# A change to a kernel

A Trainium2 kernel in raw Bass. Each change is traced through the code before it is run; then its result is given, and at the end why.

## The inputs

From the reference program:

~~~python
kernel_name = 'mk_gnn_ffn_d1_gnn_r8_c30e21'
~~~

The reference program's inputs, by name, type and shape:

~~~text
x: float32 [6250, 256]
src: int32 [200000]
dst: int32 [200000]
L0_gnn_W: float32 [256, 256]
L0_gnn_b: float32 [256]
L0_ffn_W_gat: float32 [256, 16]
L0_ffn_att_src: float32 [4, 4]
L0_ffn_att_dst: float32 [4, 4]
L0_ffn_b_gat: float32 [16]
L0_ffn_ln_gamma: float32 [16]
L0_ffn_ln_beta: float32 [16]
L0_ffn_W1: float32 [4, 256, 512]
L0_ffn_b1: float32 [4, 512]
L0_ffn_W2: float32 [4, 512, 256]
L0_ffn_b2: float32 [4, 256]
L0_ffn_edge_index: int32 [2, 131072]
~~~

## The kernel

This version passes the check below. Parts that the changes do not touch are left out, as marked.

~~~python
from contextlib import ExitStack, contextmanager
import numpy as np
import concourse.bass as bass
from concourse import mybir
F32 = mybir.dt.float32
F16 = mybir.dt.float16
I32 = mybir.dt.int32
ALU = mybir.AluOpType
ACT = mybir.ActivationFunctionType
AX = mybir.AxisListType
RED = bass.bass_isa.ReduceOp
ds = bass.ds
P = 128
D = 256
EPS = 1e-5
CH = 16
GROUP = CH * P
AGW = D + 1
TAB_SCALE = 1024.0
HEADS, NX = 4, 4
HX = HEADS * NX
XSCALE = 1024.0
LO = 512
NJ = LO // P
BC = 8
ROWW = HEADS + HEADS * (1 + NX)
VAL = HEADS * (1 + NX)
LEVEL = 8.0
DEN_SCALE = 4096.0
FULL = 16384.0
BIG = 1e30
HID = 512
class Chain:
    def __init__(self, eng, sem):
        self.eng, self.sem, self.base, self.n = eng, sem, 0, 0
    def link(self, *instructions):
        self.mark(*instructions)
        self.catch()
    def mark(self, *instructions):
        instructions[-1].then_inc(self.sem, 1)
        self.n += 1
    def catch(self):
        self.eng.wait_ge(self.sem, self.base + self.n)
    @contextmanager
    def loop(self, count, steps):
        base, n = self.base, self.n
        with self.eng.Fori(0, count) as i:
            self.base, self.n = i * steps + (base + n), 0
            yield i
            assert self.n == steps, (self.n, steps)
        self.base, self.n = base, n + count * steps
def gnn_moe(nc, x, src, dst, W, b, W_gat, att_src, att_dst, b_gat, ln_g, ln_b, W1, b1, W2, b2, edges, out):
    N = x.shape[0]
    NT = -(-N // P)
    LAST = N - (NT - 1) * P
    NE = src.shape[0]
    NG = -(-NE // GROUP)
    TAIL = NE - (NG - 1) * GROUP
    NA = edges.shape[1]
    NB = NA // (BC * P)
    NHI = -(-N // LO)
    NTP = NHI * NJ
    HIV = NHI * VAL
    NE_X = W1.shape[0]
    PADN = NT * P - 1
    LOB_LEVEL = 16 * (NB // 2 + 1)
    ROWS_LEVEL = 16 * BC * NB // 2
    BT = 7
    assert NT % BT == 0 and NG % 2 == 0 and NB % 2 == 0 and NA % (BC * P) == 0
    NI = NG // 2
    WSTEP = 2 * NE_X * HID // NI
    WIDE = 2 * NE_X * HID - (NI - 1) * WSTEP
    LAG = 1
    BATCHES = ((0, 4), (4, 3))
    table = nc.dram_tensor("ln_table", (NT * P, 2 * D), F16, kind="Internal").ap()
    lo_rows = nc.dram_tensor("lo_rows", (NB + 2, BC * P), F16, kind="Internal").ap()
    atable = nc.dram_tensor("att_table", (NTP * P, ROWW), F32, kind="Internal").ap()
    with ExitStack() as ctx:
        def sb(name, shape, dt, where=ctx):
            return where.enter_context(nc.sbuf_tensor(name, shape, dt))
        def sem(name):
            return ctx.enter_context(nc.semaphore(name))
        X = sb("X", [P, (NT + 1) * D], F32)
        AG = sb("AG", [P, (NT + 1) * AGW], F32)
        identf = sb("identf", [P, P], F32)
        H = sb("H", [P, NTP, HX], F32)
        acc = sb("acc", [P, NTP, VAL], F32)
        sc = sb("sc", [P, 16], F32)
        g0 = ExitStack()
        lohi = sb("lohi", [P, NB + 1, 2, BC], F32, g0)
        asrc_idx = sb("asrc_idx", [P, NB + 2, BC], I32, g0)
        g0_end = nc.sbuf_base
        g0.close()
        A16 = sb("A16", [P, NTP, HX], F32)
        B16 = sb("B16", [P, NTP, HX], F32)
        m1 = sb("m1", [P, NTP], F32)
        m2 = sb("m2", [P, NTP], F32)
        m3 = sb("m3", [P, NTP], F32)
        scr4 = sb("scr4", [P, NTP, NX], F32)
        rank = sb("rank", [P, NTP, NX], F32)
        cmp = sb("cmp", [P, NTP], F32)
        pick = sb("pick", [P, NTP, NX], F32)
        s1 = sb("s1", [P, NTP], F32)
        s2 = sb("s2", [P, NTP], F32)
        dexp = sb("dexp", [P, NTP], F32)
        assert nc.sbuf_base < g0_end
        rest_of_edges = sb("rest_of_edges", [P, g0_end - nc.sbuf_base], mybir.dt.uint8)
        iota_lo = sb("iota_lo", [P, LO], F16)
        minus_node = sb("minus_node", [P, NJ], F32)
        consts = sb("consts", [P, 8], F32)
        W_sb = sb("W_sb", [P, 2, D], F32)
        WT = sb("WT", [P, 2, D], F32)
# ... lines 113 to 123 left out
        g1 = ExitStack()
        ring = sb("ring", [P, 2 * CH, 2 * D + 2], F16, g1)
        OH = sb("OH", [P, CH, 2 * P], F16, g1)
        drel_all = sb("drel_all", [P, NG * CH], F32, g1)
        sidx_all = sb("sidx_all", [P, (NG + 2) * CH], I32, g1)
        drelw = sb("drelw", [P, CH], F32, g1)
        sstage = sb("sstage", [P, 2 * CH], I32, g1)
        info = sb("info", [1, 4 * NG], I32, g1)
        cols = sb("cols", [P, 16], I32, g1)
# ... lines 133 to 145 left out
        dgs = sb("dgs", [P, 4], F32, g1)
        ready = sb("ready", [1, 8, NG // 2 + 2], F32, g1)
        turn = sb("turn", [1, NG // 2 + 3], I32, g1)
        W_see = sb("W_see", [P, 2, WIDE], F32, g1)
        b1_see = sb("b1_see", [NE_X * HID // P, P], F32, g1)
# ... lines 151 to 153 left out
        S = sb("S", [P, 2, BC, LO], F16, g3)
        lob = sb("lob", [P, 2, BC * P], F16, g3)
        ST = sb("ST", [P, 2, NJ, BC * P], F16, g3)
        Hm = sb("Hm", [P, BC, HIV], F16, g3)
        M = sb("M", [P, 2, BC, 2 * HIV], F16, g3)
# ... lines 159 to 173 left out
        AS = sb("AS", [P, NTP, HEADS], F32, g3)
        AD = sb("AD", [P, NTP, HEADS], F32, g3)
        ADs = sb("ADs", [P, NTP, HEADS], F32, g3)
        NTB = sb("NTB", [P, NTP, ROWW], F32, g3)
# ... lines 178 to 188 left out
        SF = S[:, :, :, :].rearrange("p a r n -> p (a r n)").bitcast(F32)
        L = SF[:, 0:NTP * VAL].rearrange("p (t f) -> p t f", f=VAL)
# ... lines 191 to 209 left out
        PS = ctx.enter_context(nc.psum_tensor("PS", [P, 8, 512], F32))
# ... lines 211 to 251 left out
        y_ready = sem("y_ready")
# ... lines 253 to 282 left out
        agg_done = sem("agg_done")
# ... lines 284 to 302 left out
        dve_go = sem("dve_go")
        gate_steps = sem("gate_steps")
        sp_go = sem("sp_go")
        away_ready = sem("away_ready")
        rows_used = sem("rows_used")
        loh_ready = sem("loh_ready")
        lo_stored = sem("lo_stored")
        lob_in = [sem(f"lob_in{h}") for h in range(2)]
        turned_kept = sem("turned_kept")
        lo_hot_ready = sem("lo_hot_ready")
        spread_ready = sem("spread_ready")
        rows_in = [sem(f"rows_in{h}") for h in range(2)]
        arows_in = [sem(f"arows_in{h}") for h in range(2)]
        LEVEL_SEMS = [away_ready, rows_used, turned_kept, lo_hot_ready, spread_ready, estaged, att_go, turned, lev_ready, e_ready, w_ready, self_e, self_w, mg_ready, mg_exp, level_done, ad_done, acc_done, sums_ready, level_steps]
        block = ctx.enter_context(nc.Block())
        x_t = x[0:(NT - 1) * P, :].rearrange("(t p) d -> p t d", p=P)
        out_t = out[0:(NT - 1) * P, :].rearrange("(t p) d -> p t d", p=P)
        X3 = X[:, :].rearrange("p (t d) -> p t d", d=D)
        AG3 = AG[:, :].rearrange("p (t n) -> p t n", n=AGW)
        AGh = AG[:, :].bitcast(F16).rearrange("p (t n) -> p t n", n=2 * AGW)
        PSF = PS[:, :, :].rearrange("p a b -> p (a b)")
        YT, PROD, XNT, HOUT = 2 * 512, 3 * 512, 4 * 512, 5 * 512
        def left_over(eng):
            return (eng.value_load(turn[0:1, NI + 1:NI + 2], min_val=0, max_val=NT - 1),
                    eng.value_load(turn[0:1, NI + 2:NI + 3], min_val=1, max_val=NT))
        def tile_of(eng, j):
            return eng.value_load(turn[0:1, ds(j, 1)], min_val=0, max_val=NT)
        def nth_left(done, u):
            return nc.s_assert_within(done + u, 0, NT - 1, skip_runtime_bounds_check_because="done and left are NT together")
        def x_of(tile):
            return X[:, ds(tile * D, D)]
        table_t = table.rearrange("(t p) w -> p t w", p=P)
        atable_t = atable.rearrange("(t p) w -> p t w", p=P)
        AGf = AG[:, :]
        en = AGf[:, 0:2 * BC * P].bitcast(I32)
        eni = AGf[:, 2 * BC * P:4 * BC * P].bitcast(I32)
        ef = AGf[:, 4 * BC * P:7 * BC * P]
        E1 = BC * P
        EDGES_END = 7 * BC * P + BC * P // 2
        loh = AGf[:, 7 * BC * P:7 * BC * P + BC * P // 2].bitcast(F16)
        def w_chunk(c):
            if c < 4:
                k, e = c // 2, c % 2 * 2
                return W1h[:, 0, k, e:e + 2, :], W1h[:, 1, k, e:e + 2, :], wstage1[:, k, e:e + 2, :], 0
            return W2h[:, 0, c - 4, :, :], W2h[:, 1, c - 4, :, :], wstage2[:, c - 4, :, :], 1
        def bcast(dram_row, n):
            return dram_row.to_broadcast([P, n])
        def flat(a):
            return a.rearrange("(a n) -> a n", a=1)
        @block.sync
        def _(sp):
            sp.wait_ge(pads_set, 2)
            for nat_t, e in ((srcn, src), (dstn, dst)):
                sp.dma_start(nat_t[0:NG - 1, :], e[0:(NG - 1) * GROUP].rearrange("(g e) -> g e", e=GROUP)).then_inc(edges_loaded, 16)
                sp.dma_start(nat_t[NG - 1:NG, 0:TAIL], flat(e[(NG - 1) * GROUP:NE])).then_inc(edges_loaded, 16)
            sp.dma_start(X3[0:LAST, NT - 1, :], x[(NT - 1) * P:N, :]).then_inc(x_loaded, 16)
            for a in range(4):
                q = (NT - 1) // 4
                sp.dma_start(X3[:, a * q:(a + 1) * q, :], x_t[:, a * q:(a + 1) * q, :]).then_inc(x_loaded, 16)
            for a in range(2):
                sp.dma_start(en[:, a * E1:(a + 1) * E1], edges[a:a + 1, :].rearrange("a (q e) -> (a q) e", e=E1)).then_inc(edges2_loaded, 16)
# ... lines 364 to 369 left out
            with sp.Fori(0, NT // BT) as i:
                for h, (k0, nk) in enumerate(BATCHES):
                    sp.wait_ge(lo_ready, i * 2 + (h + 1))
                    sp.dma_start(table_t[:, ds(i * BT + k0, nk), :], tstage[:, k0:k0 + nk, :]).then_inc(table_stored, 16)
                sp.wait_ge(table_stored, i * 32 + 32)
                sp.sem_inc(tslot_free, 1)
# ... lines 376 to 382 left out
            with sp.Fori(0, NI) as i:
                sp.wait_ge(see_free, i + 1)
                for a, flat_w in enumerate((W1_flat, W2_flat)):
                    sp.dma_start(W_see[:, a, :], flat_w[:, ds(i * WSTEP, WIDE)]).then_inc(see_loaded, 16)
            sp.wait_ge(ext_reduced, 1)
            sp.wait_ge(nlev_ready, 1)
            levels = sp.value_load(nlev[0:1, 0:1], min_val=1, max_val=1 << 17)
            with sp.Fori(0, levels) as lv:
                sp.dma_start(lob[:, 0, :], bcast(lo_rows[0:1, :], BC * P)).then_inc(lob_in[0], 16)
# ... lines 392 to 394 left out
                with sp.Fori(0, NB // 2) as i:
                    for h in range(2):
                        sp.wait_ge(away_ready, i * 2 + (h + 1))
                        sp.dma_start(lob[:, h, :], bcast(lo_rows[ds(i * 2 + (h + 2), 1), :], BC * P)).then_inc(lob_in[h], 16)
                for h in range(2):
                    sp.wait_ge(lob_in[h], lv * LOB_LEVEL + LOB_LEVEL)
# ... lines 401 to 411 left out
            with sp.Fori(0, NT // NJ) as i:
                sp.wait_ge(o_used, i * 4 + 6)
                sp.dma_start(out_t[:, ds(i * NJ, NJ), :], X3[:, ds(i * NJ, NJ), :]).then_inc(stored, 16)
            sp.wait_ge(o_used, (NT // NJ) * 4 + 6)
            sp.dma_start(out[(NT - 1) * P:N, :], X3[0:LAST, NT - 1, :]).then_inc(stored, 16)
            sp.wait_ge(stored, 16 * (NT // NJ + 1))
        @block.gpsimd
        def _(pool):
# ... lines 420 to 428 left out
            with pool.Fori(0, NG // 2) as i:
                for h in range(2):
                    pool.wait_ge(staged, i * 2 + (h + 1))
                    pool.sem_inc(pool_go, 1)
                    pool.wait_ge(table_stored, 32 * (NT // BT))
                    for k in range(h * CH, (h + 1) * CH):
                        pool.indirect_dma_start(ring[:, k, 0:2 * D], None, table,
                                                bass.IndirectOffsetOnAxis(ap=sstage[:, k:k + 1], axis=0)).then_inc(rows_in[h], 16)
# ... lines 437 to 440 left out
            pool.wait_ge(nlev_ready, 1)
            levels = pool.value_load(nlev[0:1, 0:1], min_val=1, max_val=1 << 17)
            with pool.Fori(0, levels) as lv:
                pool.wait_ge(atable_stored, lv * 16 + 16)
# ... lines 445 to 459 left out
        def _(act):
            act.wait_ge(pads_set, 2)
            with act.Fori(0, NT // BT) as i:
# ... lines 463 to 465 left out
                for h, (k0, nk) in enumerate(BATCHES):
# ... lines 467 to 470 left out
                    for k in range(k0, k0 + nk):
                        last = nc.scalar.activation(tstage[:, k, D:2 * D], X3[:, ds(i * BT + k, 1), :].rearrange("p a d -> p (a d)"), ACT.Identity,
                                                    bias=shift[:, k:k + 1], scale=rstd[:, k:k + 1])
                    last.then_inc(hi_ready, 1)
            act.wait_ge(idx_ready, 1)
            def stage(i, h):
                before = act.value_load(info[0:1, ds(i * 2 + (NG + 2 + h), 1)], min_val=0, max_val=32 * NG)
                act.wait_ge(win_done, before + 1)
                act.wait_ge(idx_ready, 1)
                nc.scalar.copy(sstage[:, h * CH:(h + 1) * CH], sidx_all[:, ds((i * 2 + h) * CH, CH)]).then_inc(staged, 1)
            def mean(j, tile):
                act.wait_ge(scales_ready, j + 1)
                act.wait_ge(idx_ready, 1)
                nc.scalar.activation(y[:, :], AG[:, ds(tile * AGW, D)], ACT.Copy, scale=dgs[:, 2:3]).then_inc(y_ready, 1)
            def keep_yT(j):
                act.wait_ge(yT_turned, j + 1)
                nc.scalar.copy(yT[:, :, :].rearrange("p a n -> p (a n)"), PSF[:, YT:YT + D]).then_inc(yT_ready, 1)
            def deviation(j):
                act.wait_ge(node_stats, j + 1)
                nc.scalar.activation(std[:, 0:1], mv[:, 0, 1:2], ACT.Sqrt, bias=consts[:, 1:2], scale=XSCALE ** -2).then_inc(node_std, 1)
            def keep_xT(j):
                act.wait_ge(xn_turned, j + 1)
                nc.scalar.copy(xT[:, :, :].rearrange("p a n -> p (a n)"), PSF[:, XNT:XNT + D]).then_inc(xT_ready, 1)
            def keep_high(tile):
                nc.scalar.copy(AGh[:, ds(tile, 1), 0:D].rearrange("p a n -> p (a n)"), PSF[:, XNT:XNT + D]).then_inc(xh_kept, 1)
            stage(0, 0)
            stage(0, 1)
            mean(0, NT)
            keep_yT(0)
            deviation(0)
            with act.Fori(0, NI) as i:
                before, now = tile_of(act, i), tile_of(act, i + 1)
                stage(i + 1, 0)
                mean(i + 1, now)
                keep_xT(i)
                keep_yT(i + 1)
                keep_high(before)
                stage(i + 1, 1)
                deviation(i + 1)
            keep_xT(NI)
            keep_high(tile_of(act, NI))
            done, left = left_over(act)
            with act.Fori(0, left) as u:
                j, tile = u + (NI + 1), nth_left(done, u)
                mean(j, tile)
                keep_yT(j)
                deviation(j)
                keep_xT(j)
                keep_high(tile)
            act.wait_ge(nlev_ready, 1)
            levels = act.value_load(nlev[0:1, 0:1], min_val=1, max_val=1 << 17)
            with act.Fori(0, levels) as lv:
                def stage_rows(q, h):
                    nc.scalar.copy(istage[:, h * BC:(h + 1) * BC],
                                   asrc_idx[:, ds(q, 1), :].rearrange("p a r -> p (a r)")).then_inc(estaged, 1)
                def one_hot_columns(h):
                    for j in range(NJ):
                        last = nc.scalar.activation(ST[:, h, j, :], lob[:, h, :], ACT.Abs, bias=minus_node[:, j:j + 1])
                    last.then_inc(away_ready, 1)
                def cut(h):
                    flat_st = ST[:, h, :, :].rearrange("p j e -> p (j e)")
                    nc.scalar.activation(flat_st, flat_st, ACT.Relu, bias=1.0, scale=-1.0).then_inc(turned_kept, 1)
# ... lines 533 to 570 left out
            def hidden(base, w):
                for e in range(NE_X):
                    act.wait_ge(o_mm, base * 4 + (e + 1))
                    for c in range(HID // P + 1):
                        if c < HID // P:
                            act.wait_ge(h_mm, base * 16 + (e * 4 + c + 1))
                            act.wait_ge(hid_ready, base * 16 + (e * 4 + c + 1))
                            nc.scalar.activation(hh32[:, c, 0:w], PS[:, c, 0:w], ACT.Gelu,
                                                 bias=b1T[:, e * 4 + c:e * 4 + c + 1], scale=esc[:, 2:3]).then_inc(hid32_ready, 1)
                        if c > 0:
                            act.wait_ge(hid32_ready, base * 16 + (e * 4 + c))
                            nc.scalar.activation(hh[:, e % 2, 0, c - 1, 0:w], hh32[:, c - 1, 0:w], ACT.Copy, scale=esc[:, 3:4]).then_inc(hi_hid, 1)
# ... lines 583 to 586 left out
        def _(pe):
# ... lines 588 to 610 left out
            def turn_y(j):
                pe.wait_ge(y_ready, j + 1)
                for a in range(2):
                    last = nc.tensor.transpose(PSF[:, YT + a * P:YT + (a + 1) * P], y[:, a * P:(a + 1) * P], identf[:, :])
                last.then_inc(yT_turned, 1)
            def through_W(j):
                pe.wait_ge(yT_ready, j + 1)
                for a in range(2):
                    last = nc.tensor.matmul(PSF[:, PROD:PROD + D], yT[:, a, :], WT[:, a, :], start=(a == 0), stop=(a == 1))
                last.then_inc(mm_done, 1)
            def turn_xn(j):
                pe.wait_ge(xn_ready, j + 1)
                for a in range(2):
                    last = nc.tensor.transpose(PSF[:, XNT + a * P:XNT + (a + 1) * P], xnb[:, a * P:(a + 1) * P], identf[:, :])
                last.then_inc(xn_turned, 1)
            def h_product(j):
                pe.wait_ge(xT_ready, j + 1)
                for a in range(2):
                    last = nc.tensor.matmul(PSF[:, HOUT:HOUT + HX], xT[:, a, :], Wg[:, a, :], start=(a == 0), stop=(a == 1))
                last.then_inc(h_done, 1)
            turn_y(0)
            through_W(0)
            with pe.Fori(0, NG // 2) as i:
                for h in range(2):
                    w0 = pe.value_load(info[0:1, ds(i * 2 + (NG + 3 + h), 1)], min_val=0, max_val=32 * NG)
                    w1 = pe.value_load(info[0:1, ds(i * 2 + (NG + 4 + h), 1)], min_val=1, max_val=32 * NG)
                    pe.wait_ge(rows_in[h], i * (16 * CH) + 16 * CH)
                    pe.sem_inc(pe_go, 1)
                    with pe.Fori(w0, w1) as v:
                        pe.wait_ge(agg_done, v + 1)
                        pe.wait_ge(oh_ready, v + 1)
                        for k in range(CH):
                            for t in range(2):
                                oh = OH[:, k, t * P:(t + 1) * P]
                                nc.tensor.matmul(PS[:, t, 0:AGW], oh, ring[:, h * CH + k, D:2 * D + 1], start=(k == 0), stop=False, skip_group_check=True)
                                last = nc.tensor.matmul(PS[:, t, 0:D], oh, ring[:, h * CH + k, 0:D], start=False, stop=(k == CH - 1), skip_group_check=True)
                        last.then_inc(win_done, 1)
                    if h == 0:
# ... lines 649 to 661 left out
            pe.wait_ge(nlev_ready, 1)
            levels = pe.value_load(nlev[0:1, 0:1], min_val=1, max_val=1 << 17)
            with pe.Fori(0, levels) as lv:
                def look_up(h):
                    for r in range(BC):
                        for j in range(NJ):
                            for part in range(2):
                                last = nc.tensor.matmul(PS[:, 4 + h, r * NHI * HEADS:(r + 1) * NHI * HEADS], ST[:, h, j, r * P:(r + 1) * P],
                                                        Tad[:, part, j, :, :].rearrange("p a b -> p (a b)"),
                                                        start=(j == 0 and part == 0), stop=(j == NJ - 1 and part == 1))
                    last.then_inc(ad_done, 1)
                def add_up(h):
                    for r in range(BC):
                        for j in range(NJ):
                            for part in range(2):
                                last = nc.tensor.matmul(PS[:, j, 0:HIV], S[:, h, r, j * P:(j + 1) * P], M[:, h, r, part * HIV:(part + 1) * HIV],
                                                        start=False, stop=False, skip_group_check=True)
                    last.then_inc(acc_done, 1)
                def clear_sums(start):
                    for j in range(NJ):
                        last = nc.tensor.matmul(PS[:, j, 0:HIV], zero_l[:, :], iota_hi[:, 0:HIV], start=start, stop=not start, skip_group_check=True)
                    return last
                pe.wait_ge(lev_ready, 1)
                clear_sums(True).then_inc(acc_done, 2)
# ... lines 686 to 705 left out
            def hid_products(e, base, tile0, nt):
                for c in range(HID // P):
                    if e > 0:
                        pe.wait_ge(hid32_ready, base * 16 + ((e - 1) * 4 + c + 1))
                    for a in range(2):
                        for wpart, xpart in ((0, 0), (0, 1), (1, 0)):
                            rhs = AGh[:, ds(tile0, nt), xpart * D + a * P:xpart * D + (a + 1) * P]
                            last = nc.tensor.matmul(PS[:, c, 0:nt * P], W1h[:, wpart, a, e, c * P:(c + 1) * P], rhs,
                                                    start=(a == 0 and wpart + xpart == 0), stop=(a == 1 and wpart == 1))
                    last.then_inc(h_mm, 1)
            def out_products(e, base, nt):
                pe.wait_ge(o_used, base * 4 + (e + 1))
                pe.wait_ge(hid_ready, base * 16 + (e * 4 + 8))
                for t in range(nt):
                    o = PS[:, 4 + 2 * (e % 2) + t // 2, (t % 2) * D:(t % 2 + 1) * D]
                    for c in range(HID // P):
                        for hpart, wpart in ((0, 0), (0, 1), (1, 0)):
                            last = nc.tensor.matmul(o, hh[:, e % 2, hpart, c, t * P:(t + 1) * P], W2h[:, wpart, e, c, :],
                                                    start=(c == 0 and hpart + wpart == 0), stop=(c == HID // P - 1 and hpart == 1))
                last.then_inc(o_mm, 1)
            def experts(base, tile0, nt):
                hid_products(0, base, tile0, nt)
                for e in range(1, NE_X):
                    hid_products(e, base, tile0, nt)
                    out_products(e - 1, base, nt)
                out_products(NE_X - 1, base, nt)
            with pe.Fori(0, NT // NJ) as i:
                experts(i, i * NJ, NJ)
            experts(NT // NJ, (NT // NJ) * NJ, 1)
        @block.vector
        def _(v):
            vec = nc.vector
            steps = Chain(v, prep_steps)
            link = steps.link
            vec.memset(X3[:, NT - 1:NT + 1, :], 0.0)
            vec.memset(consts[:, 0:1], EPS)
            vec.memset(consts[:, 1:2], EPS * XSCALE ** -2)
            vec.memset(srcn[P - 32:P, :], 0).then_inc(pads_set, 1)
            vec.memset(dstn[P - 32:P, :], PADN).then_inc(pads_set, 1)
            v.wait_ge(edges_loaded, 64)
            link(vec.tensor_scalar(dstf, dstn[0:NG, :], PADN, None, ALU.min),
                 vec.tensor_scalar(srcf, srcn[0:NG, :], N - 1, None, ALU.min))
            link(vec.tensor_reduce(colf[0:NG, 0:1], dstf, AX.X, ALU.min), vec.tensor_reduce(colf[0:NG, 1:2], dstf, AX.X, ALU.max))
            link(vec.tensor_copy(cols[0:NG, 0:2], colf[0:NG, 0:2]))
            link(vec.tensor_scalar(cols[0:NG, 2:4], cols[0:NG, 0:2], 7, None, ALU.arith_shift_right))
            link(vec.tensor_copy(colf[0:NG, 2:4], cols[0:NG, 2:4]))
            link(vec.tensor_tensor(cols[0:NG, 4:5], colf[0:NG, 3:4], colf[0:NG, 2:3], ALU.subtract),
                 vec.tensor_scalar(colf[0:NG, 6:7], colf[0:NG, 2:3], float(P), None, ALU.mult))
            link(vec.tensor_scalar(cols[0:NG, 5:6], cols[0:NG, 4:5], 1, None, ALU.arith_shift_right))
            link(vec.tensor_scalar(colf[0:NG, 5:6], cols[0:NG, 5:6], 1.0, None, ALU.add),
                 vec.tensor_scalar(dstf, dstf, colf[0:NG, 6:7], None, ALU.subtract))
            v.sem_inc(nat_ready, 1)
            for r in range(8):
                v.wait_ge(nat_turned, r + 1)
                to = (sidx_all, drel_all)[r // 4][:, 0:NG * CH].rearrange("p (g k) -> p k g", k=CH)[:, 4 * (r % 4):4 * (r % 4) + 4, :]
                vec.tensor_copy(to, PS[:, r, 0:4 * NG].rearrange("p (k g) -> p k g", k=4)).then_inc(nat_evacuated, 1)
            vec.memset(info[0:1, :], 0).then_inc(info_zeroed, 1)
            v.wait_ge(info_turned, 1)
            v.wait_ge(info_zeroed, 1)
            link(vec.tensor_copy(info[0:1, 0:NG], PS[0:1, 0, 0:NG]), vec.tensor_copy(info[0:1, NG + 3:2 * NG + 4], PS[0:1, 1, 0:NG + 1]))
            R = [ready[0:1, a, :] for a in range(8)]
            pairs = info[0:1, 0:NG].rearrange("o (i two) -> o i two", two=2)
            link(vec.memset(sidx_all[:, NG * CH:(NG + 2) * CH], 0), vec.memset(ready[:, :, :], 0.0), vec.memset(turn[:, :], NT))
            link(vec.tensor_tensor(R[0][:, 0:NI], pairs[:, :, 0], pairs[:, :, 1], ALU.min))
            a, far = 0, 1
            while far < NI:
                link(vec.tensor_tensor(R[1 - a][:, 0:NI - far], R[a][:, 0:NI - far], R[a][:, far:NI], ALU.min),
                     vec.tensor_copy(R[1 - a][:, NI - far:NI], R[a][:, NI - far:NI]))
                a, far = 1 - a, far * 2
            link(vec.tensor_scalar(R[3][:, 0:NI], iota_lo[0:1, 0:NI], float(LAG), 0.0, ALU.subtract, ALU.max),
                 vec.tensor_scalar(R[2][:, 0:NI + 1], iota_lo[0:1, 0:NI + 1], 1.0, None, ALU.add))
            link(vec.tensor_tensor(R[4][:, 0:NI], R[a][:, 0:NI], R[3][:, 0:NI], ALU.min))
            link(vec.tensor_tensor(R[a][:, 0:NI], R[4][:, 0:NI], R[2][:, 0:NI], ALU.subtract))
            far = 1
            while far < NI:
                link(vec.tensor_tensor(R[1 - a][:, far:NI], R[a][:, far:NI], R[a][:, 0:NI - far], ALU.min),
                     vec.tensor_copy(R[1 - a][:, 0:far], R[a][:, 0:far]))
                a, far = 1 - a, far * 2
            link(vec.tensor_tensor(R[5][:, 1:NI + 1], R[a][:, 0:NI], R[2][:, 0:NI], ALU.add))
            link(vec.tensor_tensor(R[6][:, 0:NI], R[5][:, 1:NI + 1], R[5][:, 0:NI], ALU.subtract),
                 vec.tensor_scalar(R[7][:, 0:NI], R[5][:, 0:NI], float(NT), None, ALU.subtract))
            link(vec.tensor_tensor(R[7][:, 0:NI], R[7][:, 0:NI], R[6][:, 0:NI], ALU.mult))
            link(vec.tensor_scalar(turn[:, 1:NI + 1], R[7][:, 0:NI], float(NT), None, ALU.add),
                 vec.tensor_copy(turn[:, NI + 1:NI + 2], R[5][:, NI:NI + 1]),
                 vec.tensor_scalar(turn[:, NI + 2:NI + 3], R[5][:, NI:NI + 1], -1.0, float(NT), ALU.mult, ALU.add))
            v.wait_ge(nat_evacuated, 8)
            v.sem_inc(idx_ready, 1)
            v.sem_inc(info_ready, 1)
            link(vec.memset(AG[:, EDGES_END:], 0.0))
            v.wait_ge(x_loaded, 16 * 5)
            v.wait_ge(pads_set, 2)
            with steps.loop(NT // BT, 12) as i:
                def tile(k):
                    return X3[:, ds(i * BT + k, 1), :].rearrange("p a d -> p (a d)")
                for h, (k0, nk) in enumerate(BATCHES):
                    link(*[vec.bn_stats(stats[:, k, :], tile(k)) for k in range(k0, k0 + nk)])
                    v.sem_inc(dve_go, 1)
                    link(*[vec.bn_aggr(mv[:, k, :], stats[:, k, :]) for k in range(k0, k0 + nk)])
                    v.sem_inc(stats_ready, 1)
                for h, (k0, nk) in enumerate(BATCHES):
                    ks = slice(k0, k0 + nk)
                    v.wait_ge(std_ready, i * 2 + (h + 1))
                    link(vec.reciprocal(rstd[:, ks], std[:, ks]))
                    link(vec.tensor_scalar(rstd[:, ks], rstd[:, ks], TAB_SCALE, None, ALU.mult))
                    link(vec.scalar_tensor_tensor(shift[:, ks], mv[:, ks, 0], -1.0, rstd[:, ks], ALU.mult, ALU.mult))
                    v.sem_inc(rstd_ready, 1)
                    link(*[vec.tensor_scalar(xs[:, k, :], tile(k), mv[:, k, 0:1], rstd[:, k:k + 1], ALU.subtract, ALU.mult) for k in range(k0, k0 + nk)])
                for h, (k0, nk) in enumerate(BATCHES):
                    ks = slice(k0, k0 + nk)
                    v.wait_ge(hi_ready, i * 2 + (h + 1))
                    vec.tensor_tensor(tstage[:, ks, 0:D], xs[:, ks, :], tstage[:, ks, D:2 * D], ALU.subtract).then_inc(lo_ready, 1)
            v.wait_ge(edges2_loaded, 32)
            link(vec.tensor_scalar(eni[:, 0:E1], en[:, E1:2 * E1], LO - 1, None, ALU.bitwise_and),
# ... lines 819 to 834 left out
            v.wait_ge(lo_stored, 32)
            vec.memset(AG[:, 0:EDGES_END], 0.0).then_inc(agg_done, 1)
            v.wait_ge(agg_done, 1)
            v.sem_inc(prep_done, 1)
            def scales(tile):
                deg = AG[:, ds(tile * AGW + D, 1)]
                steps.link(vec.tensor_scalar(dgs[:, 0:1], deg, 1.0, None, ALU.add))
                steps.link(vec.reciprocal(dgs[:, 1:2], dgs[:, 0:1]))
                steps.link(vec.tensor_scalar(dgs[:, 2:3], dgs[:, 1:2], 1.0 / TAB_SCALE, None, ALU.mult),
                           vec.tensor_tensor(dgs[:, 3:4], dgs[:, 1:2], deg, ALU.mult))
                v.sem_inc(scales_ready, 1)
            def add_means(j, tile):
                v.wait_ge(mm_done, j + 1)
                steps.link(vec.tensor_tensor(x_of(tile), x_of(tile), PSF[:, PROD:PROD + D], ALU.add))
                steps.link(vec.scalar_tensor_tensor(x_of(tile), b_bc[:, :], dgs[:, 3:4], x_of(tile), ALU.mult, ALU.add))
                v.sem_inc(dve_go, 1)
                steps.link(vec.bn_stats(stats[:, 0, :], x_of(tile)))
                v.sem_inc(dve_go, 1)
                steps.link(vec.bn_aggr(mv[:, 0, :], stats[:, 0, :]))
                v.sem_inc(node_stats, 1)
            def normalise(j, tile):
                v.wait_ge(node_std, j + 1)
                steps.link(vec.reciprocal(rstd[:, 0:1], std[:, 0:1]))
                steps.link(vec.tensor_scalar(xnb[:, :], x_of(tile), mv[:, 0, 0:1], rstd[:, 0:1], ALU.subtract, ALU.mult))
                v.sem_inc(xn_ready, 1)
            def keep_h(j, tile):
                v.wait_ge(h_done, j + 1)
                at = AGh[:, ds(tile, 1), :].rearrange("p a n -> p (a n)")
                steps.mark(vec.tensor_scalar(H[:, ds(tile, 1), :].rearrange("p a n -> p (a n)"), PSF[:, HOUT:HOUT + HX], 1.0 / XSCALE, None, ALU.mult))
                v.wait_ge(xh_kept, j + 1)
                steps.link(vec.tensor_tensor(at[:, D:2 * D], xT[:, :, :].rearrange("p a n -> p (a n)"), at[:, 0:D], ALU.subtract))
            v.wait_ge(small_loaded, 16 * 8)
            steps = Chain(v, see_steps)
            link = steps.link
            link(vec.memset(wmax[:, :], 0.0))
            v.sem_inc(see_free, 1)
            def see(i):
                v.wait_ge(see_loaded, i * 32 + 32)
                steps.link(vec.tensor_reduce(wtmp[:, :], W_see[:, :, :], AX.X, ALU.max, apply_absolute_value=True))
                steps.link(vec.tensor_tensor(wmax[:, 0:2], wmax[:, 0:2], wtmp[:, :], ALU.max))
                v.sem_inc(see_free, 1)
            def window_rows():
                for k in range(CH):
                    last = vec.tensor_scalar(OH[:, k, :], iota_lo[:, 0:2 * P], drelw[:, k:k + 1], None, ALU.is_equal)
                last.then_inc(oh_ready, 1)
            def move_window(w):
                v.wait_ge(oh_ready, w + 1)
                vec.tensor_scalar(drelw[:, :], drelw[:, :], 2.0 * P, None, ALU.subtract).then_inc(win_steps, 1)
                v.wait_ge(win_steps, w + 1)
            def add_window(w, tile):
                v.wait_ge(win_done, w + 2)
                at = AG[:, ds(tile * AGW, 2 * AGW)].rearrange("p (t n) -> p t n", t=2)
                vec.tensor_tensor(at, at, PS[:, 0:2, 0:AGW], ALU.add).then_inc(agg_done, 1)
                v.wait_ge(agg_done, w + 2)
                v.sem_inc(dve_go, 1)
            scales(NT)
            add_means(0, NT)
            with steps.loop(NI, 13) as i:
                for h in range(2):
                    vec.tensor_copy(drelw[:, :], drel_all[:, ds((i * 2 + h) * CH, CH)]).then_inc(drel_ready, 1)
                    v.wait_ge(drel_ready, i * 2 + (h + 1))
                    window_rows()
                    w0 = v.value_load(info[0:1, ds(i * 2 + (NG + 3 + h), 1)], min_val=0, max_val=32 * NG)
                    w1 = v.value_load(info[0:1, ds(i * 2 + (NG + 4 + h), 1)], min_val=1, max_val=32 * NG)
                    t0 = v.value_load(info[0:1, ds(i * 2 + h, 1)], min_val=0, max_val=NT - 1)
                    move_window(w0)
                    if h == 0:
                        before, now = tile_of(v, i), tile_of(v, i + 1)
                        normalise(i, before)
                        scales(now)
                    else:
                        add_means(i + 1, now)
                        keep_h(i, before)
                        see(i)
                    add_window(w0, t0)
                    with v.If(w0 + 1 < w1):
                        with v.Fori(w0 + 1, w1) as w:
                            window_rows()
                            move_window(w)
                            add_window(w, nc.s_assert_within(t0 + (w - w0) * 2, 0, NT - 1,
                                                             skip_runtime_bounds_check_because="the windows of a group end with its last tile"))
            normalise(NI, tile_of(v, NI))
            keep_h(NI, tile_of(v, NI))
# ... lines 918 to 920 left out
            with steps.loop(left, 11) as u:
                j, tile = u + (NI + 1), nth_left(done, u)
                scales(tile)
                add_means(j, tile)
                normalise(j, tile)
                keep_h(j, tile)
# ... lines 927 to 958 left out
            link(*[vec.tensor_copy(Tp[0][:, :, j, :], AD4[:, :, j, :]) for j in range(NJ)])
            link(*[ops(Tp[1][:, :, j, :], AD4[:, :, j, :], Tp[0][:, :, j, :], ALU.subtract) for j in range(NJ)])
            v.wait_ge(iota_hi_ready, 1)
            levels = v.value_load(nlev[0:1, 0:1], min_val=1, max_val=1 << 17)
            NTH = [P, NTP, HEADS]
            with v.Fori(0, levels) as lv:
                steps = Chain(v, level_steps)
                link = steps.link
                Gb = Gk[:, :].unsqueeze(1).to_broadcast(NTH)
                link(vec.tensor_scalar(Gk1[:, :], Gk[:, :], LEVEL, None, ALU.subtract), ops(n3[:, :, :], AS[:, :, :], Gb, ALU.is_le),
                     ops(n1[:, :, :], AD[:, :, :], Gb, ALU.add))
                link(ops(n2[:, :, :], AS[:, :, :], Gk1[:, :].unsqueeze(1).to_broadcast(NTH), ALU.is_gt))
                link(ops(n2[:, :, :], n2[:, :, :], n3[:, :, :], ALU.mult))
                link(ops(NTB[:, :, 0:HEADS], AS[:, :, :], n2[:, :, :], ALU.mult), vec.tensor_scalar(n3[:, :, :], n2[:, :, :], 1.0, BIG, ALU.subtract, ALU.mult))
                link(ops(NTB[:, :, 0:HEADS], NTB[:, :, 0:HEADS], n3[:, :, :], ALU.add))
                v.sem_inc(atable_ready, 1)
                v.sem_inc(lev_ready, 1)
                def copy_stage(q, h):
                    link(vec.tensor_copy(estage[:, h, :], lohi[:, ds(q, 1), :, :].rearrange("p a b r -> p (a b r)")))
                def hot(h, r):
                    return vec.tensor_scalar(S[:, h, r, :], iota_lo[:, :], estage[:, h, r:r + 1], None, ALU.is_equal)
                copy_stage(0, 0)
                v.sem_inc(spread_ready, 1)
                with steps.loop(NB // 2, 2 * 9) as i:
                    for h in range(2):
# ... lines 984 to 1005 left out
                        steps.catch()
                        vec.tensor_tensor(ez[:, :, :], ez2[:, :, :], er2[:, :, :], ALU.subtract).then_inc(e_ready, 1)
                        steps.mark(vec.tensor_copy(estage[:, 1 - h, :], lohi[:, ds(i * 2 + (h + 1), 1), :, :].rearrange("p a b r -> p (a b r)")))
                        hot(h, 5)
                        hot(h, 6)
# ... lines 1011 to 1017 left out
                        link(vec.tensor_copy(vh[:, :, 0, :], val[:, :, :]))
                        link(vec.tensor_tensor(vh[:, :, 1, :], val[:, :, :], vh[:, :, 0, :], ALU.subtract))
                        for part in range(2):
                            last = vec.tensor_tensor(M[:, h, :, part * HIV:(part + 1) * HIV].rearrange("p r (t f) -> p r t f", f=VAL),
# ... lines 1022 to 1025 left out
                link(vec.scalar_tensor_tensor(n3[:, :, :], n2[:, :, :], 0.2, n2[:, :, :], ALU.mult, ALU.max))
                link(ops(n2[:, :, :], n3[:, :, :], n4[:, :, :], ALU.subtract))
                link(vec.tensor_copy(n1[:, :, :], n4[:, :, :]))
                v.sem_inc(self_e, 1)
# ... lines 1030 to 1040 left out
                link(ops(Rsh[:, :, :], Rsh[:, :, :], n2[:, :, :], ALU.add))
                link(ops(n2[:, :, :], n1[:, :, :], Rsh[:, :, :], ALU.subtract))
                v.sem_inc(mg_ready, 1)
                v.wait_ge(mg_exp, 1)
# ... lines 1045 to 1053 left out
            link(vec.tensor_scalar(esc[:, 8:11], extr[:, 10:13], 1e-20, None, ALU.max))
            link(vec.reciprocal(esc[:, 6:8], esc[:, 8:10]), vec.scalar_tensor_tensor(esc[:, 11:12], esc[:, 8:9], float(D), esc[:, 10:11], ALU.mult, ALU.add),
                 vec.tensor_scalar(esc[:, 2:3], esc[:, 8:9], 1.0 / (FULL * XSCALE), None, ALU.mult))
            link(vec.tensor_scalar(esc[:, 0:2], esc[:, 6:8], FULL, None, ALU.mult), vec.reciprocal(esc[:, 5:6], esc[:, 11:12]),
# ... lines 1058 to 1069 left out
            link(vec.tensor_scalar(m1[:, :], m1[:, :], 1.0 / HX, None, ALU.mult))
            link(ops(A16[:, :, :], A16[:, :, :], m1[:, :].unsqueeze(2).to_broadcast(T1), ALU.subtract))
            link(ops(B16[:, :, :], A16[:, :, :], A16[:, :, :], ALU.mult))
            link(vec.tensor_reduce(m2[:, :], B16[:, :, :], AX.X, ALU.add))
# ... lines 1074 to 1087 left out
            for place, to in ((0.0, s1), (1.0, s2)):
                link(vec.tensor_scalar(pick[:, :, :], rank[:, :, :], place, None, ALU.is_equal))
                link(ops(B16[:, :, 0:NX], pick[:, :, :], scr4[:, :, :], ALU.mult))
                link(vec.tensor_reduce(to[:, :], B16[:, :, 0:NX], AX.X, ALU.add))
            link(ops(cmp[:, :], s2[:, :], s1[:, :], ALU.subtract))
            v.sem_inc(gate_in, 1)
            v.wait_ge(gate_exp, 1)
# ... lines 1095 to 1104 left out
            for c in range(8):
                v.wait_ge(w_split, c + 1)
                hi, lo, st, a = w_chunk(c)
                last = vec.scalar_tensor_tensor(lo, st, esc[:, a:a + 1], hi, ALU.mult, ALU.subtract)
            link(last)
            v.sem_inc(exp_ready, 2)
            v.sem_inc(o_used, 2)
            v.sem_inc(hid_ready, 4)
            def low_parts(e, base, w):
                for c in range(HID // P):
                    v.wait_ge(hi_hid, base * 16 + (e * 4 + c + 1))
                    vec.scalar_tensor_tensor(hh[:, e % 2, 1, c, 0:w], hh32[:, c, 0:w], esc[:, 3:4], hh[:, e % 2, 0, c, 0:w],
                                             ALU.mult, ALU.subtract).then_inc(hid_ready, 1)
            def gated(e, base, tile0, nt):
                ats = [X3[:, ds(tile0 + t, 1), :].rearrange("p a d -> p (a d)") for t in range(nt)]
                for t in range(nt):
                    last = vec.scalar_tensor_tensor(ats[t], b2_bc[:, e * D:(e + 1) * D], gate[:, ds((tile0 + t) * NX + e, 1)], ats[t], ALU.mult, ALU.add)
                last.then_inc(bias_added, 1)
                v.wait_ge(bias_added, base * 4 + (e + 1))
                v.wait_ge(o_mm, base * 4 + (e + 3))
                for t in range(nt):
                    last = vec.scalar_tensor_tensor(ats[t], PS[:, 4 + 2 * (e % 2) + t // 2, (t % 2) * D:(t % 2 + 1) * D],
                                                    gates[:, ds((tile0 + t) * NX + e, 1)], ats[t], ALU.mult, ALU.add)
                last.then_inc(o_used, 1)
                v.wait_ge(o_used, base * 4 + (e + 3))
            def add_experts(base, tile0, nt):
                low_parts(0, base, nt * P)
                for e in range(1, NE_X):
                    low_parts(e, base, nt * P)
                    gated(e - 1, base, tile0, nt)
                gated(NE_X - 1, base, tile0, nt)
            with v.Fori(0, NT // NJ) as i:
                add_experts(i, i * NJ, NJ)
            add_experts(NT // NJ, (NT // NJ) * NJ, 1)
_INS = ['x', 'src', 'dst', 'L0_gnn_W', 'L0_gnn_b', 'L0_ffn_W_gat', 'L0_ffn_att_src', 'L0_ffn_att_dst', 'L0_ffn_b_gat',
        'L0_ffn_ln_gamma', 'L0_ffn_ln_beta', 'L0_ffn_W1', 'L0_ffn_b1', 'L0_ffn_W2', 'L0_ffn_b2', 'L0_ffn_edge_index']
_OUTS = [((6250, 256), 'float32')]
def kernel(**inputs):
    import numpy as _np
    import concourse.bacc as _bacc
    from concourse import mybir as _mybir
    from concourse.bass_utils import run_bass_kernel_spmd as _run
    nc = _bacc.Bacc("TRN2", target_bir_lowering=False, num_devices=1)
    arrays, args = {}, []
    for name in _INS:
        a = _np.ascontiguousarray(inputs[name])
        arrays[f"in_{name}_dram"] = a
        args.append(nc.dram_tensor(f"in_{name}_dram", a.shape, _mybir.dt.from_np(a.dtype), kind="ExternalInput").ap())
    for i, (shape, dtype) in enumerate(_OUTS):
        dt = _mybir.dt.from_np(_np.dtype(dtype))
        args.append(nc.dram_tensor(f"out_{i}_dram", shape, dt, kind="ExternalOutput").ap())
    gnn_moe(nc, *args)
    r = _run(nc, [arrays], core_ids=[0])
    got = tuple(r.results[0][f"out_{i}_dram"] for i in range(len(_OUTS)))
    return got[0]
~~~

## The check

Each version is built for the chip and then run in the instruction-level simulator with its race detector on. The run must end, and the outputs must be finite and agree with the reference within bounds. A version can fail by a data race, a semaphore race, a deadlock, NaN or inf, wrong values, a read of memory that it has not written, or a refusal by the build. The simulator fills memory that was never written with NaN and refuses most reads of bytes that still belong to an earlier tile.

## Change 1, to the kernel above

~~~diff
--- before.py
+++ after.py
@@ -52,6 +52,7 @@
 def gnn_moe(nc, x, src, dst, W, b, W_gat, att_src, att_dst, b_gat, ln_g, ln_b, W1, b1, W2, b2, edges, out):
     N = x.shape[0]
     NT = -(-N // P)
+    SPARE = NT + 1
     LAST = N - (NT - 1) * P
     NE = src.shape[0]
     NG = -(-NE // GROUP)
@@ -80,8 +81,8 @@
             return where.enter_context(nc.sbuf_tensor(name, shape, dt))
         def sem(name):
             return ctx.enter_context(nc.semaphore(name))
-        X = sb("X", [P, (NT + 1) * D], F32)
-        AG = sb("AG", [P, (NT + 1) * AGW], F32)
+        X = sb("X", [P, (SPARE + 1) * D], F32)
+        AG = sb("AG", [P, (SPARE + 1) * AGW], F32)
         identf = sb("identf", [P, P], F32)
         H = sb("H", [P, NTP, HX], F32)
         acc = sb("acc", [P, NTP, VAL], F32)
@@ -326,7 +327,7 @@
             return (eng.value_load(turn[0:1, NI + 1:NI + 2], min_val=0, max_val=NT - 1),
                     eng.value_load(turn[0:1, NI + 2:NI + 3], min_val=1, max_val=NT))
         def tile_of(eng, j):
-            return eng.value_load(turn[0:1, ds(j, 1)], min_val=0, max_val=NT)
+            return eng.value_load(turn[0:1, ds(j, 1)], min_val=0, max_val=SPARE)
         def nth_left(done, u):
             return nc.s_assert_within(done + u, 0, NT - 1, skip_runtime_bounds_check_because="done and left are NT together")
         def x_of(tile):
@@ -495,7 +496,7 @@
                 nc.scalar.copy(AGh[:, ds(tile, 1), 0:D].rearrange("p a n -> p (a n)"), PSF[:, XNT:XNT + D]).then_inc(xh_kept, 1)
             stage(0, 0)
             stage(0, 1)
-            mean(0, NT)
+            mean(0, SPARE)
             keep_yT(0)
             deviation(0)
             with act.Fori(0, NI) as i:
@@ -737,7 +738,7 @@
             vec = nc.vector
             steps = Chain(v, prep_steps)
             link = steps.link
-            vec.memset(X3[:, NT - 1:NT + 1, :], 0.0)
+            vec.memset(X3[:, NT - 1:SPARE + 1, :], 0.0)
             vec.memset(consts[:, 0:1], EPS)
             vec.memset(consts[:, 1:2], EPS * XSCALE ** -2)
             vec.memset(srcn[P - 32:P, :], 0).then_inc(pads_set, 1)
@@ -765,7 +766,7 @@
             link(vec.tensor_copy(info[0:1, 0:NG], PS[0:1, 0, 0:NG]), vec.tensor_copy(info[0:1, NG + 3:2 * NG + 4], PS[0:1, 1, 0:NG + 1]))
             R = [ready[0:1, a, :] for a in range(8)]
             pairs = info[0:1, 0:NG].rearrange("o (i two) -> o i two", two=2)
-            link(vec.memset(sidx_all[:, NG * CH:(NG + 2) * CH], 0), vec.memset(ready[:, :, :], 0.0), vec.memset(turn[:, :], NT))
+            link(vec.memset(sidx_all[:, NG * CH:(NG + 2) * CH], 0), vec.memset(ready[:, :, :], 0.0), vec.memset(turn[:, :], SPARE))
             link(vec.tensor_tensor(R[0][:, 0:NI], pairs[:, :, 0], pairs[:, :, 1], ALU.min))
             a, far = 0, 1
             while far < NI:
@@ -783,9 +784,9 @@
                 a, far = 1 - a, far * 2
             link(vec.tensor_tensor(R[5][:, 1:NI + 1], R[a][:, 0:NI], R[2][:, 0:NI], ALU.add))
             link(vec.tensor_tensor(R[6][:, 0:NI], R[5][:, 1:NI + 1], R[5][:, 0:NI], ALU.subtract),
-                 vec.tensor_scalar(R[7][:, 0:NI], R[5][:, 0:NI], float(NT), None, ALU.subtract))
+                 vec.tensor_scalar(R[7][:, 0:NI], R[5][:, 0:NI], float(SPARE), None, ALU.subtract))
             link(vec.tensor_tensor(R[7][:, 0:NI], R[7][:, 0:NI], R[6][:, 0:NI], ALU.mult))
-            link(vec.tensor_scalar(turn[:, 1:NI + 1], R[7][:, 0:NI], float(NT), None, ALU.add),
+            link(vec.tensor_scalar(turn[:, 1:NI + 1], R[7][:, 0:NI], float(SPARE), None, ALU.add),
                  vec.tensor_copy(turn[:, NI + 1:NI + 2], R[5][:, NI:NI + 1]),
                  vec.tensor_scalar(turn[:, NI + 2:NI + 3], R[5][:, NI:NI + 1], -1.0, float(NT), ALU.mult, ALU.add))
             v.wait_ge(nat_evacuated, 8)
@@ -887,8 +888,8 @@
                 vec.tensor_tensor(at, at, PS[:, 0:2, 0:AGW], ALU.add).then_inc(agg_done, 1)
                 v.wait_ge(agg_done, w + 2)
                 v.sem_inc(dve_go, 1)
-            scales(NT)
-            add_means(0, NT)
+            scales(SPARE)
+            add_means(0, SPARE)
             with steps.loop(NI, 13) as i:
                 for h in range(2):
                     vec.tensor_copy(drelw[:, :], drel_all[:, ds((i * 2 + h) * CH, CH)]).then_inc(drel_ready, 1)
@@ -1145,6 +1146,12 @@
     from concourse import mybir as _mybir
     from concourse.bass_utils import run_bass_kernel_spmd as _run
     nc = _bacc.Bacc("TRN2", target_bir_lowering=False, num_devices=1)
+    inputs = dict(inputs)
+    _n = 200000
+    _p = _np.arange(_n)[::-1].copy()
+    _m = 24576 * 8
+    _p[:_m] = _p[:_m].reshape(8, 24576 // 64, 64).transpose(0, 2, 1).reshape(-1)
+    inputs['src'] = _np.asarray(inputs['src'])[_p]; inputs['dst'] = _np.asarray(inputs['dst'])[_p]
     arrays, args = {}, []
     for name in _INS:
         a = _np.ascontiguousarray(inputs[name])
~~~

### Trace

**Step 1. The hunks in order.**
- New constant `SPARE = NT + 1`. With N = 6250, NT is 49 and SPARE is 50.
- `X` and `AG` grow from 50 to 51 tiles: +1024 B and +1028 B per partition.
- `tile_of` bound rises to 50; it is used by ACT, DVE and the unseen PE lines, if they call it.
- `mean(0, SPARE)` on ACT reads AG tile 50.
- The DVE memset of `X3` covers tiles 48 to 50.
- `turn` is filled with 50, and `R[7]` and `turn[:, 1:NI + 1]` use 50 as the idle value.
- `scales(SPARE)` and `add_means(0, SPARE)` touch AG and X tile 50.
- The wrapper permutes `src` and `dst` together: reversed, then transposed inside eight blocks of 24576.

**Step 2. Is tile 50 written before it is read?** `vec.memset(X3[:, NT - 1:SPARE + 1, :], 0.0)` zeroes X tiles 48, 49 and 50. For AG, `EDGES_END = 7 * BC * P + BC * P // 2` is 7168 + 512 = 7680, and `link(vec.memset(AG[:, EDGES_END:], 0.0))` runs to the new end, 51·257 = 13107. Tile 50 occupies columns 12850 to 13106. `link` waits on its own semaphore, so the zeros have landed before `scales(SPARE)`. ACT's `mean(0, SPARE)` waits `scales_ready`, which DVE raises after that. For X, DVE passes `v.wait_ge(pads_set, 2)` and many links before `add_means`. The bytes exist.

**Step 3. Bounds at tile 50.** `x_of(50)` is columns 12800 to 13055 of 13056. The degree column is 50·257 + 256 = 13106, the last one. `AGh` has 51 tiles of 514. `keep_h` writes `H[:, ds(tile, 1), :]`; NHI is 13, NTP is 52, so 50 is inside. All fit, and `tile_of` allows up to 50.

**Step 4. Does the idle tile stay finite and zero?** Degree 0 gives `dgs[1] = 1` and `dgs[3] = 0`. The mean of zeros is 0, the product 0, and X tile 50 stays 0. Variance 0 gives std = sqrt of the positive constant in `consts[:, 1:2]`, so the reciprocal is finite and xn is 0. `keep_high` and `keep_h` write zeros over columns 0 to 511 of the fp16 view, which is fp32 columns 0 to 255; the degree column 256 is untouched. Every repeat behaves the same.

**Step 5. The schedule arithmetic.** R[6] is `R5[i+1] - R5[i]`. R4 is a minimum of two nondecreasing rows: the suffix minimum of group first tiles, and max(i − 1, 0). R4 − (i + 1) then falls by at most 1 per step, so its prefix minimum plus i + 1 rises by 0 or 1. Then `turn[i+1] = (R5[i] − 50)·R6 + 50` is R5[i] when R6 is 1, else 50. The replacement is consistent in both lines. `turn[NI + 2]` rightly keeps `float(NT)`: left = 49 − done. `turn[0]` is 50 from the memset, matching the prologue's tile.

**Step 6. Is a tile still being summed when its turn comes?** In trip i the tile R5[i], when R6 is 1, is below R5[i+1], which is at most the smallest first tile of pairs i and later. `add_window` for those pairs starts at t0, so it never reaches down to that tile. Earlier pairs' adds precede it with `v.wait_ge(agg_done, w + 2)`. This holds for any edge order, because the suffix minimum is formed from the permuted data. If every R5 is 0, done = 0 and left = 49, and both lie in the bounds of `left_over`; `nth_left` runs 0 to 48 and j from 50 to 98.

**Step 7. Window counts for the permuted edges.** There are 98 groups and 49 pairs, and the tail has 1344 edges. The rest of the tail row holds PADN = 6271, tile 48. After reversal the tail group can span tiles 0 to 48: difference 48, shifted 24, plus 1 gives 25 windows. The worst total is 98·25 = 2450, below 32·98 = 3136. The last window begins at tile 48 and adds into tiles 48 and 49. Tile 49 receives zeros, since no dst exceeds 6271. It lies in the zeroed part of AG, and no longer shares bytes with the idle tile.

**Step 8. Can many windows per group break the semaphores?** PE waits `agg_done >= v + 1` and `oh_ready >= v + 1`; DVE waits `win_done >= w + 2`, then increments `agg_done`. For window 0: PE needs the starting 1 of `agg_done`, given after the AG memset. DVE's `move_window(w)` only needs `oh_ready`. For the 25th window, DVE writes OH only after `add_window` of the 24th, so after PE's matmuls have read it. `stage` reads the prefix of the previous group that used the slot, and for trip 1, h = 0, index NG + 4 is the end of group 0, so `win_done >= end + 1` holds back the ring overwrite. DVE reading banks 0 and 1 is ordered against PE through the same pair. The initial `win_done` increment is in unseen lines.

**Step 9. Data races on tile 50.** ACT's `keep_high(before)` writes AG tile 50; DVE reads it in `keep_h` after `xh_kept`. ACT's `mean(i + 1, now)` reads it after `scales(now)`, and the following DVE write comes only after `mm_done`, which depends on `y_ready`. ACT's `keep_high(before)` and its earlier `mean` on the same queue are ordered further by `yT_turned` and `xn_turned`. There is no open pair.

**Step 10. H tile 49.** Formerly `keep_h` wrote H tile 49 at least once, from `turn[0]`; now it writes tile 50, and nothing printed writes tile 49. Does a later full read such as the attention sums over `NTP` find it unwritten? The initialisation of H is in left-out lines. Tiles 50 and 51 of H needed an initial value in the passing kernel, so some fill exists; whether it starts at NT is not visible. No printed line shows a fault.

**Step 11. Values and space.** `src` and `dst` are indexed by one permutation of 200000 entries (196608 of them transposed), so sums differ only in fp32 order, and `edges` is untouched. The SBUF growth is 2052 B; the total cannot be formed from the printed lines. Sync's loads of `x` and stores of `out` use tiles 0 to 48 only.

**Step 12. Weighing.** The riskiest new accesses are the reads of AG tile 50, closed by `vec.memset(AG[:, EDGES_END:], 0.0)`, and of X tile 50, closed by the widened memset. What remains open is unseen: the fill of H and the space total. The forecast is that the check passes; failing that, an unwritten read of H tile 49 would be the likeliest.

Verdict before the run: it passes the check (chance of passing: 73 in 100).

### Result

The version passed the check.

## Why change 1 passed

A near version failed with a data race:

~~~text
RaceCondition: Single-core race (core 0)
READ(AG) without proper synchronization with prior op WRITE(AG) which is DVE instruction #375, but this READ is only synchronized with DVE instructions through #373.
Prior Instruction I-2928 : DVE TensorTensor out=[dt.float32@AG_set:R[DVE_tmp_2939][[12850, 128], [1, 514]]] in=[dt.float32@AG_set:R[DVE_tmp_2939][[12850, 128], [1, 514]], dt.float32@PS_set:[[4096, 128], [512, 2], [1, 257]]] op=AluOpType.add  update:S[agg_done]++1
[cut]
~~~

From that version to this one (the hunks that bear on the fault; 4 others are left out):

~~~diff
--- before.py
+++ after.py
@@ -53,4 +53,5 @@
     N = x.shape[0]
     NT = -(-N // P)
+    SPARE = NT + 1
     LAST = N - (NT - 1) * P
     NE = src.shape[0]
@@ -81,6 +82,6 @@
         def sem(name):
             return ctx.enter_context(nc.semaphore(name))
-        X = sb("X", [P, (NT + 1) * D], F32)
-        AG = sb("AG", [P, (NT + 1) * AGW], F32)
+        X = sb("X", [P, (SPARE + 1) * D], F32)
+        AG = sb("AG", [P, (SPARE + 1) * AGW], F32)
         identf = sb("identf", [P, P], F32)
         H = sb("H", [P, NTP, HX], F32)
@@ -766,5 +767,5 @@
             R = [ready[0:1, a, :] for a in range(8)]
             pairs = info[0:1, 0:NG].rearrange("o (i two) -> o i two", two=2)
-            link(vec.memset(sidx_all[:, NG * CH:(NG + 2) * CH], 0), vec.memset(ready[:, :, :], 0.0), vec.memset(turn[:, :], NT))
+            link(vec.memset(sidx_all[:, NG * CH:(NG + 2) * CH], 0), vec.memset(ready[:, :, :], 0.0), vec.memset(turn[:, :], SPARE))
             link(vec.tensor_tensor(R[0][:, 0:NI], pairs[:, :, 0], pairs[:, :, 1], ALU.min))
             a, far = 0, 1
@@ -784,7 +785,7 @@
             link(vec.tensor_tensor(R[5][:, 1:NI + 1], R[a][:, 0:NI], R[2][:, 0:NI], ALU.add))
             link(vec.tensor_tensor(R[6][:, 0:NI], R[5][:, 1:NI + 1], R[5][:, 0:NI], ALU.subtract),
-                 vec.tensor_scalar(R[7][:, 0:NI], R[5][:, 0:NI], float(NT), None, ALU.subtract))
+                 vec.tensor_scalar(R[7][:, 0:NI], R[5][:, 0:NI], float(SPARE), None, ALU.subtract))
             link(vec.tensor_tensor(R[7][:, 0:NI], R[7][:, 0:NI], R[6][:, 0:NI], ALU.mult))
-            link(vec.tensor_scalar(turn[:, 1:NI + 1], R[7][:, 0:NI], float(NT), None, ALU.add),
+            link(vec.tensor_scalar(turn[:, 1:NI + 1], R[7][:, 0:NI], float(SPARE), None, ALU.add),
                  vec.tensor_copy(turn[:, NI + 1:NI + 2], R[5][:, NI:NI + 1]),
                  vec.tensor_scalar(turn[:, NI + 2:NI + 3], R[5][:, NI:NI + 1], -1.0, float(NT), ALU.mult, ALU.add))
~~~

The place that could break is the idle turn. With no tile ready, `turn` points ACT's `mean(i + 1, now)` at a dummy tile. In the `h == 0` half DVE runs `scales(now)`, whose `scales_ready` releases that read. It then reaches that half's window adds, which wait only for `win_done`; nothing makes the last of them and the ACT read wait for each other.

`add_window` writes two tiles, `ds(tile * AGW, 2 * AGW)`. Destinations are clamped to `PADN` = 6271, tile 48, so a window starting at 48 also writes tile 49. In the near version the dummy was `NT` = 49. Its message shows that add: 514 = 2·257 elements, in rows of 12850 = 50·257. The read is ordered after DVE instructions only through #373, while the write is #375. The message does not name the reader; ACT's `mean` of tile 49 is likely.

`SPARE = NT + 1`, the wider `AG`, the `turn` fill and the `float(SPARE)` arithmetic move the dummy to tile 50, which no window reaches. The rule, that a read needs an order after a prior write of the same bytes, comes from the message; the reach of two tiles comes from the code. The passing kernel also idled on `NT`; its unpermuted edge order likely kept high windows out of idle trips.

On a chip. No chip run of this version is shown, and a pass in the simulator leaves that open.

The trace in hindsight. The forecast was right. Step 7 decided it: the last window begins at tile 48, writes 48 and 49, and "no longer shares bytes with the idle tile". Step 9 holds for tile 50 because `add_window` cannot reach it. It did not spell out that the `h == 0` add precedes the `mm_done` wait, which is why a dummy at 49 races. Recounted: 98 groups, tail 1344, 25·98 = 2450 windows at most, left tiles j from 50 to 98, AG end 13107. Step 10 rested on left-out lines for the fill of `H`, step 8 for the first `win_done` increment, step 11 for the space total; the pass settles these doubts for this build and input.

To carry over. When a scheduled loop parks idle turns on a dummy tile, check that no multi-tile write issued in the same trip, here the two-tile window add starting at the last real tile, reaches the dummy while another engine reads it.
